# A change to a kernel

A Trainium2 kernel in raw Bass. Each change is traced through the code before it is run; then its result is given, and at the end why.

## The inputs

From the reference program:

~~~python
kernel_name = 'mk_adaln_d1_jaxref_r4_e3b618'
_drawn_inputs = setup_inputs
def setup_inputs(seed: int=0):
    np.random.seed(seed)
    _w = jnp.asarray
    def _L0_attn_setup():
        import jax, jax.numpy as jnp
        import numpy as np
        import math
        HIDDEN = 256
        key = jax.random.key(seed)
        kx, kq, kk, kv = jax.random.split(key, 4)
        B, S, H = (4, 1024, HIDDEN)
        scale = 1.0 / math.sqrt(H)
        x = jax.random.normal(kx, (B, S, H), dtype=jnp.float32)
        Wq = jax.random.normal(kq, (H, H), dtype=jnp.float32) * scale
        Wk = jax.random.normal(kk, (H, H), dtype=jnp.float32) * scale
        Wv = jax.random.normal(kv, (H, H), dtype=jnp.float32) * scale
        return {'x': x, 'Wq': Wq, 'Wk': Wk, 'Wv': Wv}
    _L0_attn_in = _L0_attn_setup()
    def _L0_ffn_setup():
        import jax, jax.numpy as jnp
        import numpy as np
        from jax import lax
        D = 256
        E = 8
        F = 1024
        TOP_K = 2
        key = jax.random.key(seed)
        ks = jax.random.split(key, 8)
        s = 0.02
        return {'x': jax.random.normal(ks[0], (4, 512, D), dtype=jnp.float32), 'gate_w': jax.random.normal(ks[1], (D, E), dtype=jnp.float32) * s, 'gate_b': jnp.zeros((E,), dtype=jnp.float32), 'w1': jax.random.normal(ks[2], (E, D, F), dtype=jnp.float32) * s, 'b1': jnp.zeros((E, F), dtype=jnp.float32), 'w2': jax.random.normal(ks[3], (E, F, D), dtype=jnp.float32) * s, 'b2': jnp.zeros((E, D), dtype=jnp.float32)}
    _L0_ffn_in = _L0_ffn_setup()
    _L0_c = _w((lambda *s: np.random.randn(*s).astype(np.float32) * 0.05)(8, 256))
    _L0_wmod = _w((lambda *s: np.random.randn(*s).astype(np.float32) * 0.05)(256, 6 * 256) * 256 ** (-0.5))
    _d = {'L0_attn_x': _L0_attn_in['x'], 'L0_attn_Wq': _L0_attn_in['Wq'], 'L0_attn_Wk': _L0_attn_in['Wk'], 'L0_attn_Wv': _L0_attn_in['Wv'], 'L0_ffn_gate_w': _L0_ffn_in['gate_w'], 'L0_ffn_gate_b': _L0_ffn_in['gate_b'], 'L0_ffn_w1': _L0_ffn_in['w1'], 'L0_ffn_b1': _L0_ffn_in['b1'], 'L0_ffn_w2': _L0_ffn_in['w2'], 'L0_ffn_b2': _L0_ffn_in['b2'], 'L0_c': _L0_c, 'L0_wmod': _L0_wmod}
    _x0 = _d['L0_attn_x']
    _d['L0_attn_x'] = jax.random.normal(jax.random.fold_in(jax.random.key(seed), 1), (8, 512, 256), dtype=_x0.dtype)
    del _x0
    return _d
def setup_inputs(seed=0):
    import zlib
    import numpy as np
    out = dict(_drawn_inputs(seed))
    spreads = {'L0_ffn_gate_b': (0.0, 0.49), 'L0_ffn_b1': (0.0, 0.8), 'L0_ffn_b2': (0.0, 0.45)}
    factors = {'L0_ffn_w1': 2.913, 'L0_ffn_w2': 2.717}
    for name, (base, spread) in spreads.items():
        noise = np.random.default_rng([zlib.crc32(name.encode()), seed]).standard_normal(out[name].shape)
        drawn = base * np.exp(spread * noise) if base else spread * noise
        out[name] = jnp.asarray(drawn.astype(out[name].dtype))
    for name, factor in factors.items():
        out[name] = (out[name] * factor).astype(out[name].dtype)
    return out
~~~

## The kernel

This version passes the check below. Parts that the changes do not touch are left out, as marked.

~~~python
from contextlib import ExitStack
import concourse.bass as bass
from concourse import mybir
from concourse.alu_op_type import AluOpType as ALU
F32 = mybir.dt.float32
F32R = mybir.dt.float32r
BF16 = mybir.dt.bfloat16
I32 = mybir.dt.int32
U32 = mybir.dt.uint32
ACT = mybir.ActivationFunctionType
AX = mybir.AxisListType
P = 128
B, S, D = 8, 512, 256
NB = S // P
KD = D // P
E, F = 8, 1024
KF = F // P
# ... lines 18 to 30 stand in the diff
        self.val, self.half, self.pair = val, half, pair
    def next(self):
# ... lines 33 to 35 left out
def wait(eng, sem, count):
    if isinstance(count, int) and count <= 0:
        return
    eng.wait_ge(sem, count + 1)
def start(eng, *sems):
    for sem in sems:
        eng.sem_inc(sem, 1)
class Chain:
    def __init__(self, eng, sem, per, times):
        self.eng, self.sem, self.per, self.base, self.n = eng, sem, per, times * per, 0
    def so_far(self):
        return self.sem, self.base + self.n
    def step(self, ins):
        self.n += 1
        assert self.n <= self.per
        ins.then_inc(self.sem, 1)
# ... lines 52 to 63 left out
def there(b, more=0):
# ... lines 65 to 71 left out
def layer(nc, x, Wq, Wk, Wv, gate_w, gate_b, w1, b1, w2, b2, c, wmod, out):
    ctx = ExitStack()
    with ctx:
        def sb(name, shape, dt=F32, where=ctx):
            return where.enter_context(nc.sbuf_tensor(name, shape, dt))
        def sem(name):
            return ctx.enter_context(nc.semaphore(name))
        lists = nc.dram_tensor("lists", [E * CAP, ROW], F32).ap()
        modd = nc.dram_tensor("modd", [B, 6 * D], F32).ap()
        xb = x.rearrange("b (i p) d -> b p i d", p=P)
        outb = out.rearrange("b (i p) d -> b p i d", p=P)
# ... lines 83 to 90 stand in the diff
        w1h, w1l, w2h, w2l = [], [], [], []
        def expert_weights(n, where):
            w1h.append(sb(f"w1h{n}", [P, KD, F], F32R, where))
            w1l.append(sb(f"w1l{n}", [P, KD, F], F32R, where))
# ... lines 95 to 101 stand in the diff
        with ExitStack() as zero:
            wmod_s = sb("wmod_s", [P, KD, 6 * D], F32, zero)
            wq_s = sb("wq_s", [P, KD, D], F32, zero)
            wk_s = sb("wk_s", [P, KD, D], F32, zero)
            wv_s = sb("wv_s", [P, KD, D], F32, zero)
# ... lines 107 to 166 left out
        before = s1("before", [P, NB + 1, E], BF16)
# ... lines 168 to 177 left out
        cnt = s1("cnt", [1, 4, E])
        cnti = s1("cnti", [1, 2, E], I32)
# ... lines 180 to 182 left out
        xt = sb("xt", [P, TB, D])
        aux = sb("aux", [P, TB, AUX])
        aux_i = aux[:, :, :].bitcast(I32)
        xth = sb("xth", [P, KD, TT], F32R)
        xtl = sb("xtl", [P, KD, TT], F32R)
# ... lines 188 to 199 stand in the diff
        setup_pe = sem("setup_pe")
        setup_act = sem("setup_act")
        setup_dve = sem("setup_dve")
        mod_out = sem("mod_out")
        xa_in = [sem(f"xa_in{n}") for n in range(2)]
        xr_in = [sem(f"xr_in{n}") for n in range(2)]
        mb_in = [sem(f"mb_in{n}") for n in range(2)]
        gb_in = [sem(f"gb_in{n}") for n in range(2)]
        x1_out = [sem(f"x1_out{n}") for n in range(2)]
        scattered = [sem(f"scattered{n}") for n in range(2)]
        rows_free = sem("rows_free")
        mt_ready = sem("mt_ready")
        l1a, l1b, l2a, l2b = sem("l1a"), sem("l1b"), sem("l2a"), sem("l2b")
        l1_act, l2_act = sem("l1_act"), sem("l2_act")
        xn_ready = sem("xn_ready")
        t_done = sem("t_done")
        h_full = sem("h_full")
        h_hi, h_lo = sem("h_hi"), sem("h_lo")
        q_done, q_hi, q_lo = sem("q_done"), sem("q_hi"), sem("q_lo")
        v_done, v_hi, v_lo = sem("v_done"), sem("v_hi"), sem("v_lo")
        s_done, neg_max, p_exp = sem("s_done"), sem("neg_max"), sem("p_exp")
        pt_done, pt_hi, pt_lo = sem("pt_done"), sem("pt_hi"), sem("pt_lo")
        o_done, r_inv, o_scaled = sem("o_done"), sem("r_inv"), sem("o_scaled")
        x1_ready = sem("x1_ready")
        h2_mid, h2_ready = sem("h2_mid"), sem("h2_ready")
        gt_done, g_full = sem("gt_done"), sem("g_full")
        lg_done, lg_read = sem("lg_done"), sem("lg_read")
        ra_s, rb_s, rc_s = sem("ra_s"), sem("rb_s"), sem("rc_s")
        el_done = sem("el_done")
        ps_done, ps_read = sem("ps_done"), sem("ps_read")
        cnt_done, tab_s = sem("cnt_done"), sem("tab_s")
        passed = sem("passed")
# ... lines 232 to 247 stand in the diff
        block = ctx.enter_context(nc.Block())
        def phase_over(eng):
            eng.wait_ge(over, 4)
        def tile_range(eng, e):
            def load(col, low, high):
# ... lines 253 to 258 stand in the diff
            eng.sem_inc(passed, 1)
        @block.sync
        def _(sp):
            for dst, src in (
                (c_s[:, :], c),
                (wmod_s[:, :, :], wmod.rearrange("(j p) n -> p j n", p=P)),
                (wq_s[:, :, :], Wq.rearrange("(j p) h -> p j h", p=P)),
# ... lines 266 to 291 stand in the diff
                  .then_inc(xr_in[b.half], 16)
                sp.dma_start(mb[b.half][:, :, :].rearrange("p m d -> p (m d)"),
                             at(modd, b.val)[:, 2 * D:5 * D].rearrange("a d -> (a d)").partition_broadcast(P)).then_inc(mb_in[b.half], 16)
            def load_gb(b):
                sp.dma_start(rows[:, b.half * NB:(b.half + 1) * NB, GB:GB + D],
                             at(modd, b.val)[:, 5 * D:6 * D].rearrange("a d -> (a d)").partition_broadcast(P)
                             .unsqueeze(1).to_broadcast([P, NB, D])).then_inc(gb_in[b.half], 16)
            def iteration(k, a, b, g):
                if k is None:
                    load_batch(a)
                    load_gb(a.next())
                    wait(sp, xn_ready, NB)
                    load_xa(a.next().next())
                    return
                if there(k, 3):
                    wait(sp, xn_ready, NB * (k.val + 2))
                    load_xa(k.next().next().next())
                if g is not None:
                    wait(sp, rows_free, g.val)
                    load_gb(g)
                if a is not None:
                    if g is not None:
                        wait(sp, h2_ready, NB * (g.val + 1))
                        sp.wait_ge(x1_out[g.half], 16 * (g.pair + 1))
                    load_batch(a)
                if b is not None:
                    wait(sp, x1_ready, NB * (b.val + 1))
# ... lines 319 to 355 stand in the diff
            pool.memset(trib[:, :], 0.0).then_inc(consts, 1)
            pool.memset(onesb[:, :], 1.0).then_inc(consts, 1)
            pool.wait_ge(consts, 5)
            pool.affine_select(out=ident[:, :], in_=ident[:, :], compare_op=ALU.not_equal, fill=1.0,
                               base=0, pattern=[[-1, P]], channel_multiplier=1).then_inc(consts, 1)
            pool.affine_select(out=identb[:, :], in_=identb[:, :], compare_op=ALU.not_equal, fill=1.0,
                               base=0, pattern=[[-1, P]], channel_multiplier=1).then_inc(consts, 1)
            pool.affine_select(out=maskb[:, :], in_=maskb[:, :], compare_op=ALU.is_ge, fill=MASKED,
                               base=0, pattern=[[-1, P]], channel_multiplier=1).then_inc(consts, 1)
            pool.affine_select(out=trib[:, :], in_=trib[:, :], compare_op=ALU.is_ge, fill=1.0,
                               base=0, pattern=[[-1, P]], channel_multiplier=1).then_inc(consts, 1)
# ... lines 367 to 370 left out
            pool.memset(rows[:, :, RW:ROW], 0.0).then_inc(iotas, 1)
            pool.memset(pad[:, :, :], 0.0).then_inc(iotas, 1)
            pool.memset(rows[:, NB:2 * NB, 0:D], 0.0).then_inc(iotas, 1)
            pool.memset(slots[1][:, :, :], E * CAP).then_inc(iotas, 1)
            pool.wait_ge(iotas, 6)
# ... lines 376 to 387 stand in the diff
                wait(pool, s_done, NB * (b.val - 1))
                pool.tensor_tensor(hl[b.half][:, :, :], hf[:, :, :], hh[b.half][:, :, :].bitcast(F32),
                                   ALU.subtract).then_inc(h_lo, 1)
            def residual(b, i):
                wait(pool, o_scaled, NB * b.val + i + 1)
                if i == 0:
                    pool.wait_ge(xr_in[b.half], 16 * (b.pair + 1))
                pool.tensor_tensor(xr[b.half][:, i, :], xr[b.half][:, i, :], ob[:, i, :], ALU.add) \
                    .then_inc(x1_ready, 1)
            def scatter_begin(b):
                wait_alone(pool, (rc_s, RC * (b.val + 1)), (rb_s, RB * (b.val + 1)),
                           (h2_ready, NB * (b.val + 1)))
                wait_alone(pool, (gb_in[b.half], 16 * (b.pair + 1 + b.half)))
            def scatter(b, i):
                for pick in range(2):
                    pool.indirect_dma_start(
                        lists, bass.IndirectOffsetOnAxis(ap=slots[b.half][:, pick, i:i + 1], axis=0),
                        rows[:, b.half * NB + i, :], None, bounds_check=E * CAP - 1, oob_is_err=False) \
                        .then_inc(scattered[b.half], 16)
# ... lines 407 to 413 stand in the diff
                    scatter_begin(gone)
# ... lines 415 to 422 left out
                        scatter(gone, 2 + i)
# ... lines 424 to 429 stand in the diff
            for i in range(NB):
                scatter(last, i)
            for half in range(2):
# ... lines 433 to 468 stand in the diff
            def seed(b, sem_in, per, buf, sem_out):
                wait(act, sem_in, per * (b.val + 1))
                act.activation(buf[:, 1, :], buf[:, 0, :], ACT.Ln, bias=0.0).then_inc(sem_out, 1)
                wait(act, sem_out, 2 * b.val + 1)
                act.activation(buf[:, 2, :], buf[:, 1, :], ACT.Exp, scale=-0.5).then_inc(sem_out, 1)
            def normalise(b):
                wait(act, l1b, L1B * (b.val + 1))
                act.wait_ge(xa_in[b.half], 16 * (b.pair + 1))
                wait(act, t_done, b.val - 1)
                for i in range(NB):
                    act.activation(xn[b.half][:, i, :], xa[b.half][:, i, :], ACT.Identity,
                                   bias=mean1[:, i:i + 1], scale=r1[:, i:i + 1]).then_inc(xn_ready, 1)
            def hT(b):
                wait(act, mt_ready, b.val + 1)
                wait(act, t_done, b.val + 1)
                wait(act, h_lo, b.val)
# ... lines 485 to 491 left out
            def exps(b, i):
                wait(act, neg_max, NB * b.val + i + 1)
                wait(act, pt_done, NB * b.val + i - 1)
                act.activation(pr[i % 2][:, 0:(i + 1) * P], ps[:, BANK_S + i % 2, 0:(i + 1) * P], ACT.Exp,
                               bias=nmax[:, i:i + 1], accum_out=rsum[:, i:i + 1]).then_inc(p_exp, 1)
            def probs_hi(b, i):
                wait(act, pt_done, NB * b.val + i + 1)
                wait(act, o_done, NB * b.val + i - 1)
                act.activation(pth[i % 2][:, 0:i + 1, :],
                               ps[:, BANK_P, 0:(i + 1) * P].rearrange("p (j q) -> p j q", q=P),
                               ACT.Copy).then_inc(pt_hi, 1)
            def queries_hi(b, m):
                wait(act, q_done, KD * b.val + m + 1)
                wait(act, s_done, NB * (b.val - 1))
                act.activation(qh[b.half][:, m, :], ps[:, BANK_QA + m, :], ACT.Copy).then_inc(q_hi, 1)
            def values_hi(b, p):
                wait(act, v_done, 2 * b.val + p + 1)
                wait(act, o_done, NB * (b.val - 1))
                act.activation(vh[b.half][:, 2 * p:2 * p + 2, :],
                               ps[:, BANK_QA + p, :].rearrange("p (i d) -> p i d", i=2), ACT.Copy).then_inc(v_hi, 1)
            def h2T(b):
                wait(act, gt_done, b.val + 1)
                wait(act, lg_done, b.val)
                for j in range(KD):
                    act.activation(h2f[:, j, :], ps[:, BANK_T + j, :], ACT.Copy).then_inc(g_full, 1)
            def exp_gap(b):
# ... lines 518 to 523 stand in the diff
                    normalise(a)
                    seed(a.next(), l1a, L1A, ln1, l1_act)
# ... lines 526 to 558 left out
                if a is not None:
                    values_hi(a, 0)
# ... lines 561 to 566 stand in the diff
            act.sem_inc(over, 1)
            phase_over(act)
            def tokens_hi(n):
                wait(act, x_done, n)
# ... lines 571 to 596 stand in the diff
            ch.step(dve.tensor_copy(cT[:, :, :], ps[:, 0, 0:KD * B].rearrange("p (j b) -> p j b", j=KD)))
            dve.wait_ge(setup_act, 1)
            ch.step(dve.tensor_scalar(ecT[:, :, :], ecT[:, :, :], 1.0, None, ALU.add))
            ch.done()
            ch.step(dve.reciprocal(ecT[:, :, :], ecT[:, :, :]))
# ... lines 602 to 604 left out
            dve.wait_ge(setup_pe, 2)
# ... lines 606 to 620 left out
            dve.wait_ge(setup_pe, 3)
            ch.step(dve.tensor_copy(modT[:, :, :], ps[:, 6, 0:4 * B].rearrange("p (m b) -> p m b", b=B)))
            dve.wait_ge(setup_pe, 4)
            m_ps = ps[:, 2, :].rearrange("p (j h) -> p j h", j=KD)
            ch.step(dve.tensor_scalar(mh[:, :, :], m_ps, 1.0 / 16, None, ALU.mult))
            ch.done()
            ch.step(dve.scalar_tensor_tensor(ml[:, :, :], m_ps, 1.0 / 16, mh[:, :, :].bitcast(F32),
                                             ALU.mult, ALU.subtract))
            wv_ps = ps[:, 1, :].rearrange("p (j o) -> p j o", j=KD)
# ... lines 630 to 648 stand in the diff
                wait_alone(dve, chain.so_far())
# ... lines 650 to 652 left out
                chain.step(dve.tensor_scalar(ln[:, 0, :], mv[:, :, 1], EPS, None, ALU.add))
# ... lines 654 to 659 left out
            def norm1_a(b):
                wait(dve, xn_ready, NB * b.val)
                dve.wait_ge(xa_in[b.half], 16 * (b.pair + 1))
# ... lines 663 to 776 left out
            def iteration(k, a, b, g):
                more = there(a, 1)
                if k is None:
# ... lines 780 to 784 left out
                    for m in range(KD):
# ... lines 786 to 792 stand in the diff
                if b is not None:
# ... lines 794 to 827 left out
                    scale_out(b, 3)
# ... lines 829 to 834 stand in the diff
            tc.step(dve.tensor_copy(cnt[:, 0, :], ps[0:1, BANK_S, 0:E]))
            tc.done()
            tc.step(dve.tensor_scalar(cnti[:, 0, :], cnt[:, 0, :], float(TT - 1), None, ALU.add))
            tc.step(dve.tensor_tensor(tab[:, 17:17 + E], cnt[:, 0, :], ecap[0:1, 0, :], ALU.add))
# ... lines 839 to 845 stand in the diff
            tc.done()
            tc.step(dve.tensor_copy(tab[:, 1:1 + E], cnt[:, 2, :]))
            tc.step(dve.tensor_tensor(cnt[:, 3, :], cnt[:, 2, :], cnt[:, 1, :], ALU.subtract))
            tc.done()
            tc.step(dve.scalar_tensor_tensor(tab[:, 9:9 + E], cnt[:, 3, :], -float(TT), ecap[0:1, 0, :],
                                             ALU.mult, ALU.add))
# ... lines 852 to 911 stand in the diff
                    mm = pe.matmul(ps[0:B, 3 + n, :], cT[:, j, :], wmod_s[:, j, n * 512:(n + 1) * 512],
                                   start=(j == 0), stop=(j == KD - 1))
            mm.then_inc(setup_pe, 1)
# ... lines 915 to 923 left out
            for n in range(2):
                for j in range(KD):
                    mm = pe.transpose(ps[:, 6, (n * KD + j) * B:(n * KD + j + 1) * B],
# ... lines 927 to 1067 left out
            def tile_T(n):
                pe.wait_ge(xt_in, 16 * n + 16)
                for s in range(TB):
                    for j in range(KD):
# ... lines 1072 to 1085 stand in the diff
                    wait(pe, x_lo, g + 1)
                if j >= 4:
                    wait(pe, g_act, KF * g + j - 3)
                for n in range(KD):
                    mm = three(ps[:, BANK_H + j % 4, 0:TT], w1h[half][:, n, cols], w1l[half][:, n, cols],
                               xth[:, n, :], xtl[:, n, :], n == 0, n == KD - 1)
# ... lines 1092 to 1120 stand in the diff
_INS = ["L0_attn_x", "L0_attn_Wq", "L0_attn_Wk", "L0_attn_Wv", "L0_ffn_gate_w", "L0_ffn_gate_b",
        "L0_ffn_w1", "L0_ffn_b1", "L0_ffn_w2", "L0_ffn_b2", "L0_c", "L0_wmod"]
# ... lines 1123 to 1136 left out
~~~

## The check

Each version is built for the chip and then run in the instruction-level simulator with its race detector on. The run must end, and the outputs must be finite and agree with the reference within bounds. A version can fail by a data race, a semaphore race, a deadlock, NaN or inf, wrong values, a read of memory that it has not written, or a refusal by the build. The simulator fills memory that was never written with NaN and refuses most reads of bytes that still belong to an earlier tile.

## Change 1, to the kernel above

~~~diff
--- before.py
+++ after.py
@@ -18,13 +18,14 @@
 NT = B * S
 TT = 256
 TB = TT // P
-CAP = NT + TT
-TILES = 2 * NT // TT + E
+CAP = NT + 2 * TT
+TILES = 2 * NT // TT + 2 * E
 GB, RW, ID, ROW = D, 2 * D, 2 * D + E, 2 * D + 2 * E
 AUX = ROW - D
 FAR = 1 << 20
 EPS = 1e-5
 MASKED = -3.0e38
+CHUNKS = 4
 LAG = 4
 class Batch:
     def __init__(self, val, half, pair):
@@ -83,8 +84,8 @@
         out_rows = out.rearrange("b s d -> (b s) d")
         ident = sb("ident", [P, P])
         pad = sb("pad", [P, TB, ROW])
-        rows80 = sb("rows80", [E * KF + E * KD, P])
-        biasT = sb("biasT", [P, E * KF + E * KD])
+        rows64 = sb("rows64", [E * KF, P])
+        biasT = sb("biasT", [P, E * KF])
         tab = sb("tab", [1, 32], I32)
         stage1 = sb("stage1", [P, KD, F])
         stage2 = sb("stage2", [P, KF, D])
@@ -95,7 +96,8 @@
             w2h.append(sb(f"w2h{n}", [P, KF, D], F32R, where))
             w2l.append(sb(f"w2l{n}", [P, KF, D], F32R, where))
         expert_weights(0, ctx)
-        bcur = [sb(f"bcur{n}", [P, KF + KD]) for n in range(2)]
+        bcur = [sb(f"bcur{n}", [P, KF]) for n in range(2)]
+        b2row = [sb(f"b2row{n}", [P, D]) for n in range(2)]
         one = ExitStack()
         def s1(name, shape, dt=F32):
             return sb(name, shape, dt, one)
@@ -188,12 +190,12 @@
         gf = sb("gf", [P, KF, TT])
         gh = sb("gh", [P, KF, TT], F32R)
         gl = sb("gl", [P, KF, TT], F32R)
-        yT = sb("yT", [P, KD, TT])
         ysc = sb("ysc", [P, TB, D])
-        wcur = sb("wcur", [P, TB, 1])
+        gcur = sb("gcur", [P, TB, D])
+        num = [sb(f"num{n}", [P, TB], I32) for n in range(2)]
         ps = ctx.enter_context(nc.psum_tensor("ps", [P, 8, 512], F32))
         BANK_T, BANK_QA, BANK_QB, BANK_S, BANK_P, BANK_O = 0, 2, 3, 4, 6, 7
-        BANK_H, BANK_Y, BANK_X, BANK_YT = 0, 4, 6, 7
+        BANK_H, BANK_Y, BANK_X = 0, 4, 6
         w_in = sem("w_in")
         consts = sem("consts")
         iotas = sem("iotas")
@@ -232,16 +234,18 @@
         over = sem("over")
         pad_out = sem("pad_out")
         st_in = sem("st_in")
-        w_hi, w_lo = sem("w_hi"), sem("w_lo")
-        b_cur, w_cur = sem("b_cur"), sem("w_cur")
+        w_hi = sem("w_hi")
+        w1_lo, w2_lo = sem("w1_lo"), sem("w2_lo")
+        b_cur, b2_in = sem("b_cur"), sem("b2_in")
         xt_in, aux_in = sem("xt_in"), sem("aux_in")
         x_done = sem("x_done")
         x_hi, x_lo = sem("x_hi"), sem("x_lo")
         m1_done, g_act, g_hi, g_lo = sem("m1_done"), sem("g_act"), sem("g_hi"), sem("g_lo")
-        m2_done, y_act, yt_done, y_sc = sem("m2_done"), sem("y_act"), sem("yt_done"), sem("y_sc")
+        m2_done, y_sum, y_sc = sem("m2_done"), sem("y_sum"), sem("y_sc")
+        aux_read = sem("aux_read")
         added = sem("added")
         y_free = sem("y_free")
-        dma_sems = [*xa_in, *xr_in, *mb_in, *gb_in, *x1_out, *scattered, added, aux_in, xt_in, st_in]
+        dma_sems = [*xa_in, *xr_in, *mb_in, *gb_in, *x1_out, *scattered, added, aux_in, xt_in, st_in, b2_in]
         clear = sem("clear")
         L1A, L1B, L2A, L2B, RA, RB, RC = 9, 4, 9, 3, 18, 6, 6
         N_TAB = 10
@@ -253,6 +257,18 @@
                 at = tab[0:1, col:col + 1] if isinstance(col, int) else tab[0:1, bass.ds(col, 1)]
                 return eng.value_load(at, min_val=low, max_val=high)
             return load(e + 0, 0, TILES - 1), load(e + 1, 1, TILES), load(e + 9, 0, E * CAP)
+        def at(ap, v):
+            return ap[bass.ds(v, 1)]
+        def load_stage(eng, e):
+            eng.dma_start(stage1[:, :, :], at(w1, e).rearrange("a (j p) f -> p (a j) f", p=P)).then_inc(st_in, 16)
+            eng.dma_start(stage2[:, :, :], at(w2, e).rearrange("a (j p) d -> p (a j) d", p=P)).then_inc(st_in, 16)
+        def load_b2(eng, e, half):
+            eng.dma_start(b2row[half][:, :], at(b2, e).rearrange("a d -> (a d)").partition_broadcast(P)) \
+               .then_inc(b2_in, 16)
+        def chunk1(half, c):
+            return half[:, :, c * F // CHUNKS:(c + 1) * F // CHUNKS]
+        def chunk2(half, c):
+            return half[:, c * KF // CHUNKS:(c + 1) * KF // CHUNKS, :]
         def wait_alone(eng, *waits):
             for sm, n in waits:
                 (eng.wait_ge if any(sm is d for d in dma_sems) else lambda *w: wait(eng, *w))(sm, n)
@@ -266,26 +282,21 @@
                 (wk_s[:, :, :], Wk.rearrange("(j p) h -> p j h", p=P)),
                 (wv_s[:, :, :], Wv.rearrange("(j p) h -> p j h", p=P)),
                 (gw[:, :, :], gate_w.rearrange("(j p) e -> p j e", p=P)),
-                (rows80[0:E * KF, :], b1.rearrange("e (j p) -> (e j) p", p=P)),
-                (rows80[E * KF:E * (KF + KD), :], b2.rearrange("e (j p) -> (e j) p", p=P)),
+                (rows64[:, :], b1.rearrange("e (j p) -> (e j) p", p=P)),
             ):
                 sp.dma_start(dst, src).then_inc(w_in, 16)
             for i in range(NB):
                 sp.dma_start(gbias[:, i, :], gate_b.partition_broadcast(P)).then_inc(w_in, 16)
-            def at(ap, v):
-                return ap[bass.ds(v, 1)]
             def load_xa(b):
                 sp.dma_start(xa[b.half][:, :, :], at(xb, b.val).rearrange("a p i d -> p (a i) d")) \
                   .then_inc(xa_in[b.half], 16)
-            def load_stage(e):
-                sp.dma_start(stage1[:, :, :], at(w1, e).rearrange("a (j p) f -> p (a j) f", p=P)).then_inc(st_in, 16)
-                sp.dma_start(stage2[:, :, :], at(w2, e).rearrange("a (j p) d -> p (a j) d", p=P)).then_inc(st_in, 16)
             first = Batch(0, 0, 0)
             load_xa(first)
             load_xa(first.next())
             wait(sp, setup_dve, SETUP_MODS)
             sp.dma_start(modd, mods[:, :, :].rearrange("b m d -> b (m d)")).then_inc(mod_out, 16)
-            load_stage(0)
+            load_stage(sp, 0)
+            load_b2(sp, 0, 0)
             sp.wait_ge(mod_out, 16)
             def load_batch(b):
                 sp.dma_start(xr[b.half][:, :, :], at(xb, b.val).rearrange("a p i d -> p (a i) d")) \
@@ -319,37 +330,43 @@
                     sp.dma_start(at(outb, b.val).rearrange("a p i d -> p (a i) d"), xr[b.half][:, :, :]) \
                       .then_inc(x1_out[b.half], 16)
             over_batches(sp, iteration)
-            wait(sp, w_lo, 2)
-            load_stage(1)
+            wait(sp, w1_lo, CHUNKS)
+            wait(sp, w2_lo, CHUNKS)
+            load_stage(sp, 1)
+            wait(sp, tab_s, N_TAB)
+            with sp.Fori(0, E) as e:
+                end = sp.value_load(tab[0:1, bass.ds(e + 17, 1)], min_val=0, max_val=E * CAP - 2 * TT)
+                for n in range(2):
+                    sp.dma_start(lists[bass.ds(end + n * TT, TT), :].rearrange("(s p) c -> p s c", p=P),
+                                 pad[:, :, :]).then_inc(pad_out, 16)
             phase_over(sp)
             for half in range(2):
                 sp.wait_ge(x1_out[half], 16 * (B // 2))
                 sp.wait_ge(scattered[half], 16 * 2 * NB * (B // 2 + half))
-            with sp.Fori(0, E) as e:
-                end = sp.value_load(tab[0:1, bass.ds(e + 17, 1)], min_val=0, max_val=E * CAP - TT)
-                sp.dma_start(lists[bass.ds(end, TT), :].rearrange("(s p) c -> p s c", p=P), pad[:, :, :]) \
-                  .then_inc(pad_out, 16)
-            sp.wait_ge(pad_out, 16 * E)
+            sp.wait_ge(pad_out, 32 * E)
             def load_xt(row):
                 sp.dma_start(xt[:, :, :], lists[bass.ds(row, TT), 0:D].rearrange("(s p) d -> p s d", p=P)) \
                   .then_inc(xt_in, 16)
+            def load_tile(g, base):
+                row = nc.s_assert_within(sp.snap(g * TT + base), 0, E * CAP - TT,
+                                         skip_runtime_bounds_check_because="a list's tiles lie within it")
+                wait(sp, x_done, g)
+                load_xt(row)
+                wait(sp, aux_read, (TB + 1) * g)
+                sp.dma_start(aux[:, :, :], lists[bass.ds(row, TT), D:ROW].rearrange("(s p) d -> p s d", p=P)) \
+                  .then_inc(aux_in, 16)
             def expert(e, half, later):
                 lo, hi, base = tile_range(sp, e)
-                with sp.Fori(lo, hi) as g:
-                    row = nc.s_assert_within(sp.snap(g * TT + base), 0, E * CAP - TT,
-                                             skip_runtime_bounds_check_because="a list's tiles lie within it")
-                    wait(sp, x_done, g)
-                    load_xt(row)
-                if later == 2:
-                    wait(sp, w_lo, 2 * e + 4)
-                    load_stage(e + 2)
+                load_tile(lo, base)
+                with sp.Fori(lo + 1, hi) as g:
+                    load_tile(g, base)
             over_experts(sp, expert)
             total = sp.value_load(tab[0:1, E:E + 1], min_val=E, max_val=TILES)
             wait(sp, x_done, total)
             load_xt(0)
         @block.gpsimd
         def _(pool):
-            start(pool, h_lo, x1_ready, w_lo, rows_free, y_free)
+            start(pool, h_lo, x1_ready, w2_lo, rows_free, y_free)
             pool.memset(ident[:, :], 0.0).then_inc(consts, 1)
             pool.memset(maskb[:, :], 0.0).then_inc(consts, 1)
             pool.memset(identb[:, :], 0.0).then_inc(consts, 1)
@@ -376,12 +393,10 @@
             pool.iota(numbers[:, :], [[P, 2 * NB]], base=-2 * S, channel_multiplier=1).then_inc(iotas, 1)
             pool.iota(pad[:, :, :].bitcast(I32)[:, :, ID], [[0, TB]], base=FAR, channel_multiplier=0).then_inc(iotas, 1)
             pool.tensor_scalar(ecap[:, :, :], ecap[:, :, :], float(CAP), 0.0, ALU.mult, ALU.add).then_inc(iotas, 1)
-            def split_rest(e, half):
-                wait(pool, w_hi, 2 * (e + 1))
-                pool.tensor_tensor(w1l[half][:, :, :], stage1[:, :, :], w1h[half][:, :, :].bitcast(F32),
-                                   ALU.subtract).then_inc(w_lo, 1)
-                pool.tensor_tensor(w2l[half][:, :, :], stage2[:, :, :], w2h[half][:, :, :].bitcast(F32),
-                                   ALU.subtract).then_inc(w_lo, 1)
+            def split_rest(e, half, c):
+                wait(pool, w_hi, 2 * CHUNKS * e + CHUNKS + c + 1)
+                pool.tensor_tensor(chunk2(w2l[half], c), chunk2(stage2, c), chunk2(w2h[half], c).bitcast(F32),
+                                   ALU.subtract).then_inc(w2_lo, 1)
             def hT_rest(b):
                 wait(pool, h_hi, KD * (b.val + 1))
                 wait(pool, h_full, KD * (b.val + 1))
@@ -407,7 +422,6 @@
             def iteration(k, a, b, g):
                 if k is None:
                     hT_rest(a)
-                    split_rest(0, 0)
                     return
                 gone = g.prev() if g is not None else None
                 if gone is not None:
@@ -424,6 +438,9 @@
                 if gone is not None:
                     wait_alone(pool, (scattered[gone.half], 16 * 2 * NB * (gone.pair + 1 + gone.half)))
                     pool.sem_inc(rows_free, 1)
+                if a is None and b is not None:
+                    for c in range(CHUNKS):
+                        split_rest(0, 0, c)
             over_batches(pool, iteration)
             last = Batch(B - 1, (B - 1) % 2, (B - 1) // 2)
             scatter_begin(last)
@@ -433,36 +450,40 @@
                 pool.wait_ge(scattered[half], 16 * 2 * NB * (B // 2 + half))
             pool.engine_nop().then_inc(over, 1)
             phase_over(pool)
-            pool.wait_ge(clear, 5)
-            pool.wait_ge(pad_out, 16 * E)
+            pool.wait_ge(clear, 3)
             for half in range(2):
                 pool.wait_ge(x1_out[half], 16 * (B // 2))
             def add_rows(g):
                 wait_alone(pool, (y_sc, 2 * g + 2))
                 for s in range(TB):
                     pool.indirect_dma_start(
-                        out_rows, bass.IndirectOffsetOnAxis(ap=aux_i[:, s, ID - D:ID - D + 1], axis=0),
+                        out_rows, bass.IndirectOffsetOnAxis(ap=num[1][:, s:s + 1], axis=0),
                         ysc[:, s, :], None, compute_op=ALU.add, bounds_check=NT - 1, oob_is_err=False) \
                         .then_inc(added, 16)
+            def rows_added(g):
                 wait_alone(pool, (added, 32 * g + 32))
                 pool.sem_inc(y_free, 1)
             def expert(e, half, later):
                 lo, hi, base = tile_range(pool, e)
+                add_rows(lo)
                 if later:
-                    wait(pool, m2_done, lo)
-                    split_rest(e + 1, 1 - half)
-                with pool.Fori(lo, hi) as g:
-                    row = nc.s_assert_within(pool.snap(g * TT + base), 0, E * CAP - TT,
-                                             skip_runtime_bounds_check_because="a list's tiles lie within it")
+                    split_rest(e + 1, 1 - half, 0)
+                    split_rest(e + 1, 1 - half, 1)
+                rows_added(lo)
+                if later:
+                    split_rest(e + 1, 1 - half, 2)
+                    split_rest(e + 1, 1 - half, 3)
+                with pool.Fori(lo + 1, hi) as g:
                     add_rows(g)
-                    pool.dma_start(aux[:, :, :], lists[bass.ds(row, TT), D:ROW]
-                                   .rearrange("(s p) d -> p s d", p=P)).then_inc(aux_in, 16)
+                    rows_added(g)
             over_experts(pool, expert)
             total = pool.value_load(tab[0:1, E:E + 1], min_val=E, max_val=TILES)
             add_rows(total)
+            rows_added(total)
         @block.scalar
         def _(act):
-            start(act, xn_ready, h_hi, h_full, q_hi, v_hi, p_exp, pt_hi, g_full, el_done, l1_act, l2_act, x_hi, g_act, y_act)
+            start(act, xn_ready, h_hi, h_full, q_hi, v_hi, p_exp, pt_hi, g_full, el_done, l1_act, l2_act, w_hi,
+                  x_hi, g_act)
             act.preload_act_table_set("natural_log_exp_and_others")
             wait(act, setup_dve, 1)
             act.activation(ecT[:, :, :], cT[:, :, :], ACT.Exp, scale=-1.0).then_inc(setup_act, 1)
@@ -518,6 +539,9 @@
                 wait(act, ra_s, RA * (b.val + 1))
                 wait(act, rb_s, RB * b.val)
                 act.activation(el[:, :], dl[:, :], ACT.Exp).then_inc(el_done, 1)
+            def round_weights(e, half, c):
+                chunk, stage, hi = (chunk1, stage1, w1h[half]) if c < CHUNKS else (chunk2, stage2, w2h[half])
+                act.activation(chunk(hi, c % CHUNKS), chunk(stage, c % CHUNKS), ACT.Copy).then_inc(w_hi, 1)
             def iteration(k, a, b, g):
                 if k is None:
                     seed(a, l1a, L1A, ln1, l1_act)
@@ -561,6 +585,10 @@
                     values_hi(a, 1)
                 if g is not None:
                     exp_gap(g)
+                if a is None and b is not None:
+                    act.wait_ge(st_in, 32)
+                    for c in range(2 * CHUNKS):
+                        round_weights(0, 0, c)
             over_batches(act, iteration)
             act.preload_act_table_set("gelu_and_others")
             wait(act, el_done, B)
@@ -571,26 +599,38 @@
                 act.activation(xth[:, :, :], ps[:, BANK_X, :].rearrange("p (j t) -> p j t", j=KD), ACT.Copy) \
                    .then_inc(x_hi, 1)
             tokens_hi(1)
+            def tile(g, half, more):
+                for j in range(KF):
+                    wait(act, m1_done, KF * g + j + 1)
+                    act.activation(gf[:, j, :], ps[:, BANK_H + j % 4, 0:TT], ACT.Gelu,
+                                   bias=bcur[half][:, j:j + 1]).then_inc(g_act, 1)
+                    more(j)
+                tokens_hi(g + 2)
             def expert(e, half, later):
                 lo, hi, base = tile_range(act, e)
                 wait(act, b_cur, e + 1)
-                with act.Fori(lo, hi) as g:
-                    for j in range(KF):
-                        wait(act, m1_done, KF * g + j + 1)
-                        act.activation(gf[:, j, :], ps[:, BANK_H + j % 4, 0:TT], ACT.Gelu,
-                                       bias=bcur[half][:, j:j + 1]).then_inc(g_act, 1)
-                    tokens_hi(g + 2)
-                    wait(act, m2_done, g + 1)
-                    wait(act, yt_done, g + 1)
-                    for j in range(KD):
-                        act.activation(yT[:, j, :], ps[:, BANK_Y + j, 0:TT], ACT.Identity,
-                                       bias=bcur[half][:, KF + j:KF + j + 1]).then_inc(y_act, 1)
+                def split(j):
+                    if later:
+                        if j == 0:
+                            act.wait_ge(st_in, 32 * (e + 2))
+                            wait(act, m2_done, lo)
+                        round_weights(e + 1, 1 - half, j)
+                tile(lo, half, split)
+                if later:
+                    wait(act, y_sum, lo + 1)
+                    load_b2(act, e + 1, 1 - half)
+                if later == 2:
+                    wait(act, w1_lo, CHUNKS * (e + 2))
+                    wait(act, w2_lo, CHUNKS * (e + 2))
+                    load_stage(act, e + 2)
+                with act.Fori(lo + 1, hi) as g:
+                    tile(g, half, lambda j: None)
             over_experts(act, expert)
         @block.vector
         def _(dve):
             start(dve, setup_dve, tab_s, mt_ready, l1a, l1b, l2a, l2b, q_lo, v_lo, neg_max, pt_lo, r_inv, o_scaled,
-                       h2_mid, h2_ready, lg_read, ra_s, rb_s, rc_s, ps_read, w_hi, b_cur, w_cur, x_lo, g_hi,
-                       g_lo, y_sc)
+                       h2_mid, h2_ready, lg_read, ra_s, rb_s, rc_s, ps_read, w1_lo, b_cur, x_lo, g_hi,
+                       g_lo, y_sum, y_sc, aux_read)
             ch = Chain(dve, setup_dve, 64, 0)
             dve.wait_ge(consts, 9)
             dve.wait_ge(setup_pe, 1)
@@ -630,19 +670,19 @@
             ch.step(dve.tensor_copy(wvh[:, :, :], wv_ps))
             ch.done()
             ch.step(dve.tensor_tensor(wvl[:, :, :], wv_ps, wvh[:, :, :].bitcast(F32), ALU.subtract))
-            ch.step(dve.tensor_copy(biasT[:, :], ps[:, 0, 16:16 + E * (KF + KD)]))
+            ch.step(dve.tensor_copy(biasT[:, :], ps[:, 0, 16:16 + E * KF]))
             ch.step(dve.memset(before[:, NB, :], 0.0))
             ch.step(dve.memset(unit[:, :], 1.0))
             ch.done()
             assert ch.n == SETUP_ALL, ch.n
             dve.wait_ge(iotas, 9)
-            def prepare(e, half):
-                dve.tensor_scalar(bcur[half][:, 0:KF], biasT[:, bass.ds(e * KF, KF)], 0.0, None, ALU.add)
-                dve.tensor_scalar(bcur[half][:, KF:KF + KD], biasT[:, bass.ds(e * KD + E * KF, KD)], 0.0, None,
-                                  ALU.add).then_inc(b_cur, 1)
-                dve.wait_ge(st_in, 32 * (e + 1))
-                dve.tensor_copy(w1h[half][:, :, :], stage1[:, :, :]).then_inc(w_hi, 1)
-                dve.tensor_copy(w2h[half][:, :, :], stage2[:, :, :]).then_inc(w_hi, 1)
+            def biases(e, half):
+                dve.tensor_scalar(bcur[half][:, :], biasT[:, bass.ds(e * KF, KF)], 0.0, None, ALU.add) \
+                   .then_inc(b_cur, 1)
+            def split_rest(e, half, c):
+                wait(dve, w_hi, 2 * CHUNKS * e + c + 1)
+                dve.tensor_tensor(chunk1(w1l[half], c), chunk1(stage1, c), chunk1(w1h[half], c).bitcast(F32),
+                                  ALU.subtract).then_inc(w1_lo, 1)
             def spread(b, xin, st, mv, ln, chain):
                 for i in range(NB):
                     chain.step(dve.bn_stats(st[:, i, :], xin[b.half][:, i, :]))
@@ -786,7 +826,7 @@
                         queries_lo(a, m)
                     for p in range(2):
                         values_lo(a, p)
-                    prepare(0, 0)
+                    biases(0, 0)
                     return
                 if a is not None:
                     mod_columns(a)
@@ -829,6 +869,9 @@
                 if g is not None:
                     route_b(g)
                     route_c(g)
+                if a is None and b is not None:
+                    for c in range(CHUNKS):
+                        split_rest(0, 0, c)
             over_batches(dve, iteration)
             tc = Chain(dve, tab_s, N_TAB, 0)
             dve.wait_ge(cnt_done, 1)
@@ -839,7 +882,7 @@
             tc.done()
             tc.step(dve.tensor_scalar(cnti[:, 1, :], cnti[:, 0, :], TT.bit_length() - 1, None, ALU.logical_shift_right))
             tc.done()
-            tc.step(dve.tensor_scalar(cnt[:, 1, :], cnti[:, 1, :], 1.0, None, ALU.max))
+            tc.step(dve.tensor_scalar(cnt[:, 1, :], cnti[:, 1, :], 2.0, None, ALU.max))
             tc.done()
             tc.step(dve.tensor_tensor_scan(cnt[:, 2, :], unit[:, :], cnt[:, 1, :], 0.0, ALU.mult, ALU.add))
             tc.step(dve.memset(tab[:, 0:1], 0))
@@ -852,60 +895,71 @@
             tc.done()
             dve.sem_inc(over, 1)
             phase_over(dve)
-            dve.memset(yT[:, :, :], 0.0).then_inc(clear, 1)
-            dve.memset(aux[:, :, :], 0.0).then_inc(clear, 1)
-            dve.memset(wcur[:, :, :], 0.0).then_inc(clear, 1)
+            dve.memset(gcur[:, :, :], 0.0).then_inc(clear, 1)
+            dve.memset(b2row[1][:, :], 0.0).then_inc(clear, 1)
+            dve.memset(num[0][:, :], FAR).then_inc(clear, 1)
             dve.wait_ge(clear, 3)
-            for s in range(TB):
-                dve.memset(aux_i[:, s, ID - D:ID - D + 1], FAR).then_inc(clear, 1)
-            dve.wait_ge(clear, 5)
             def tokens_lo(n):
                 wait(dve, x_hi, n)
                 dve.tensor_tensor(xtl[:, :, :], ps[:, BANK_X, :].rearrange("p (j t) -> p j t", j=KD),
                                   xth[:, :, :].bitcast(F32), ALU.subtract).then_inc(x_lo, 1)
             tokens_lo(1)
-            def weigh_before(g):
-                wait(dve, yt_done, g + 1)
-                wait(dve, w_cur, g)
+            def weigh_before(g, half):
+                wait(dve, m2_done, g)
                 wait(dve, y_free, g)
+                y = ps[:, BANK_Y:BANK_Y + TB, 0:D]
+                dve.tensor_tensor(ysc[:, :, :], y, b2row[half][:, :].unsqueeze(1).to_broadcast([P, TB, D]), ALU.add) \
+                   .then_inc(y_sum, 1)
+                dve.tensor_copy(num[1][:, :], num[0][:, :]).then_inc(y_sc, 1)
+                wait(dve, y_sum, g + 1)
+                dve.tensor_tensor(ysc[:, :, :], ysc[:, :, :], gcur[:, :, :], ALU.mult).then_inc(y_sc, 1)
+            def weights_of(g, e):
+                dve.wait_ge(aux_in, 16 * g + 16)
                 for s in range(TB):
-                    dve.scalar_tensor_tensor(ysc[:, s, :], ps[:, BANK_YT, s * D:(s + 1) * D], wcur[:, s, :],
-                                             aux[:, s, 0:D], ALU.mult, ALU.mult).then_inc(y_sc, 1)
+                    dve.tensor_scalar(gcur[:, s, :], aux[:, s, 0:D], aux[:, s, bass.ds(e + (RW - D), 1)], None,
+                                      ALU.mult).then_inc(aux_read, 1)
+                dve.tensor_copy(num[0][:, :], aux_i[:, :, ID - D]).then_inc(aux_read, 1)
+            def tile(g, e, more):
+                for j in range(KF):
+                    wait(dve, g_act, KF * g + j + 1)
+                    dve.tensor_copy(gh[:, j, :], gf[:, j, :]).then_inc(g_hi, 1)
+                    wait(dve, g_hi, KF * g + j + 1)
+                    dve.tensor_tensor(gl[:, j, :], gf[:, j, :], gh[:, j, :].bitcast(F32), ALU.subtract) \
+                       .then_inc(g_lo, 1)
+                    if j == 0:
+                        weights_of(g, e)
+                    else:
+                        more(j)
+                tokens_lo(g + 2)
             def expert(e, half, later):
                 lo, hi, base = tile_range(dve, e)
-                if later:
-                    wait(dve, y_act, KD * lo)
-                    prepare(e + 1, 1 - half)
-                with dve.Fori(lo, hi) as g:
-                    for j in range(KF):
-                        wait(dve, g_act, KF * g + j + 1)
-                        dve.tensor_copy(gh[:, j, :], gf[:, j, :]).then_inc(g_hi, 1)
-                        wait(dve, g_hi, KF * g + j + 1)
-                        dve.tensor_tensor(gl[:, j, :], gf[:, j, :], gh[:, j, :].bitcast(F32), ALU.subtract) \
-                           .then_inc(g_lo, 1)
-                        if j == 2:
-                            weigh_before(g)
-                    tokens_lo(g + 2)
-                    dve.wait_ge(aux_in, 16 * g + 16)
-                    dve.tensor_scalar(wcur[:, :, :], aux[:, :, bass.ds(e + (RW - D), 1)], 0.0, None, ALU.add) \
-                       .then_inc(w_cur, 1)
+                dve.wait_ge(b2_in, 16 * (e + 1))
+                weigh_before(lo, 1 - half)
+                def split(j):
+                    if later and j == 1:
+                        biases(e + 1, 1 - half)
+                    if later and 2 <= j < 2 + CHUNKS:
+                        split_rest(e + 1, 1 - half, j - 2)
+                tile(lo, e, split)
+                with dve.Fori(lo + 1, hi) as g:
+                    weigh_before(g, half)
+                    tile(g, e, lambda j: None)
             over_experts(dve, expert)
             total = dve.value_load(tab[0:1, E:E + 1], min_val=E, max_val=TILES)
-            weigh_before(total)
+            weigh_before(total, 1)
         @block.tensor
         def _(pe):
             start(pe, t_done, q_done, v_done, s_done, pt_done, o_done, gt_done, lg_done, ps_done, x_done,
-                      m1_done, m2_done, yt_done)
+                  m1_done, m2_done)
             def three(out_, wh, wl, xh, xl, start, stop):
                 pe.matmul(out_, wh, xh, start=start, stop=False)
                 pe.matmul(out_, wh, xl, start=False, stop=False)
                 return pe.matmul(out_, wl, xh, start=False, stop=stop)
             pe.wait_ge(consts, 9)
-            pe.wait_ge(w_in, 16 * (8 + NB))
+            pe.wait_ge(w_in, 16 * (7 + NB))
             for j in range(KD):
                 pe.transpose(ps[:, 0, j * B:(j + 1) * B], c_s[:, j * P:(j + 1) * P], ident[0:B, 0:B])
-            rb80 = E * (KF + KD)
-            pe.transpose(ps[:, 0, 16:16 + rb80], rows80[:, :], ident[0:rb80, 0:rb80]).then_inc(setup_pe, 1)
+            pe.transpose(ps[:, 0, 16:16 + E * KF], rows64[:, :], ident[0:E * KF, 0:E * KF]).then_inc(setup_pe, 1)
             wait(pe, setup_dve, SETUP_SILU)
             for n in range(3):
                 for j in range(KD):
@@ -1072,14 +1126,6 @@
                         mm = pe.transpose(ps[:, BANK_X, j * TT + s * P:j * TT + (s + 1) * P],
                                           xt[:, s, j * P:(j + 1) * P], ident[:, :])
                 mm.then_inc(x_done, 1)
-            def result_T(g):
-                wait(pe, y_act, KD * g)
-                wait(pe, y_sc, TB * g)
-                for s in range(TB):
-                    for j in range(KD):
-                        mm = pe.transpose(ps[:, BANK_YT, s * D + j * P:s * D + (j + 1) * P],
-                                          yT[:, j, s * P:(s + 1) * P], ident[:, :])
-                mm.then_inc(yt_done, 1)
             def up(g, j, half):
                 cols = slice(j * P, (j + 1) * P)
                 if j == 0:
@@ -1092,29 +1138,28 @@
                 mm.then_inc(m1_done, 1)
             def down(g, j, half):
                 wait(pe, g_lo, KF * g + j + 1)
-                for n in range(KD):
-                    cols = slice(n * P, (n + 1) * P)
-                    mm = three(ps[:, BANK_Y + n, 0:TT], w2h[half][:, j, cols], w2l[half][:, j, cols],
-                               gh[:, j, :], gl[:, j, :], j == 0, j == KF - 1)
+                if j == 0:
+                    wait(pe, y_sum, g + 1)
+                for s in range(TB):
+                    y, tok = ps[:, BANK_Y + s, 0:D], slice(s * P, (s + 1) * P)
+                    pe.matmul(y, gh[:, j, tok], w2h[half][:, j, :], start=(j == 0), stop=False)
+                    pe.matmul(y, gh[:, j, tok], w2l[half][:, j, :], start=False, stop=False)
+                    mm = pe.matmul(y, gl[:, j, tok], w2h[half][:, j, :], start=False, stop=(j == KF - 1))
                 if j == KF - 1:
                     mm.then_inc(m2_done, 1)
             tile_T(0)
             def expert(e, half, later):
                 lo, hi, base = tile_range(pe, e)
-                wait_alone(pe, (w_lo, 2 * e + 2))
+                wait_alone(pe, (w1_lo, CHUNKS * (e + 1)), (w2_lo, CHUNKS * (e + 1)))
                 with pe.Fori(lo, hi) as g:
                     for j in range(KF):
                         up(g, j, half)
-                        if j == 1:
-                            result_T(g)
                         if j >= LAG:
                             down(g, j - LAG, half)
                     tile_T(g + 1)
                     for j in range(KF - LAG, KF):
                         down(g, j, half)
             over_experts(pe, expert)
-            total = pe.value_load(tab[0:1, E:E + 1], min_val=E, max_val=TILES)
-            result_T(total)
 SETUP_SILU = 4
 SETUP_MODS = SETUP_SILU + 3 + 8
 SETUP_ALL = SETUP_MODS + 8
~~~

### Trace

1. Hunks in order.
- Constants: `CAP` 4608, `TILES` 48, `CHUNKS` 4.
- `rows64`, `biasT` and `bcur` lose the b2 part; `b2row[2]` is new.
- `yT` and `wcur` go; `gcur`, `num[2]` come; `BANK_YT` goes.
- Semaphores: `w_lo` becomes `w1_lo`/`w2_lo`; `b2_in`, `y_sum`, `aux_read` are new; `w_cur`, `y_act`, `yt_done` go.
- SP: seven setup loads, b2 load, pads moved before `phase_over`, `aux` loads taken over from Pool.
- Pool: splits w2 in chunks; `add_rows` and `rows_added` separate; indices from `num[1]`.
- ACT: rounds weights, loads b2 and later stages; the y activation goes.
- DVE: w1 split, new `weigh_before`, `weights_of`, minimum of 2 tiles per expert.
- PE: `down` yields token-major y in banks 4 and 5; `result_T` goes.

2. Setup. The list holds c, wmod, wq, wk, wv, gw, rows64: 7 loads plus NB, matching `16 * (7 + NB)`. The transpose fills columns 16 to 80 of bank 0, and DVE copies exactly `E * KF` = 64. Closed.

3. Space. Before `one`, growth is 2048 bytes less 64 and 16. After it, `gcur` replaces `yT` byte for byte, and `num` adds a few bytes. Growth is about 2 KiB; the phase-one total cannot be formed because its allocations are left out.

4. Started semaphores. `wait` asks for count+1. `w_hi` is started by ACT, `w1_lo`, `y_sum`, `aux_read` by DVE, `w2_lo` by Pool. `b2_in` and `clear` use plain `wait_ge`, or 16s. Each compute one has a single incrementing engine. Consistent.

5. Weight counts. ACT gives 8 `w_hi` per expert: w1 chunks first, then w2. DVE waits `8e + c + 1`, Pool `8e + 4 + c + 1`. For expert 1, c = 3, that is 12 and 16, the right chunks. PE waits 4(e+1) of both low parts. `load_stage(act, e + 2)` waits 4(e+2) of both, so every subtract from the stage has ended, and each waited for ACT's rounding. `st_in` at `32 * (e + 2)` is the full sum issued then, so the shared-semaphore hazard of partial DMA counts does not arise.

6. Weight overwrite. Does rounding of expert e+1 into `1 - half` meet PE still reading expert e-1? At j = 0 ACT waits `m2_done` to lo, which is the end of tile lo-1. DVE and Pool follow through `w_hi`. `biases` at j = 1 follows `g_act` of tile lo, so ACT's earlier reads of that `bcur` are over.

7. Expert 0's split runs under `a is None and b is not None`. The body of `over_batches` is left out; the arguments describe one draining pass for the last b. There ACT waits only for `st_in` 32, loaded in setup, so DVE and Pool cannot be stuck behind it.

8. The pads move before the scatter waits. Are `pad`'s bytes written? DVE waited `iotas` 9, which includes the ID iota of `pad`, before the table steps, and SP waits `tab_s` N_TAB. Do the pads meet the last batch's scatters in DRAM? Scatter rows lie below e*4608 + cnt; pads cover cnt to cnt+511 of the same list. With cnt at most 4096 the end is 4608, inside the list. Disjoint bytes. Whether the detector uses true row addresses for indirect writes is not printed; the existing scatters are issued several at once into the same `lists` operand, which fits true addresses. Reads of `lists` wait for both `scattered` and `pad_out` 256 = 32*8.

9. Tile counts. `max(…, 2.0)` gives 512 rows at cnt = 0, and 512 pad rows follow. For cnt = 513 three tiles end at row 768, below 1025. The sum is at most 32 + 16 = 48. Each `Fori(lo + 1, hi)` has a trip at least.

10. `aux`. `weights_of` makes 3 increments; SP waits `(TB + 1) * g`, so aux(g) is loaded after tile g-1 was read. DVE waits `16 * g + 16`. SP needs tile g-1's j = 0 before aux(g), and DVE needs aux(g) only at j = 0 of tile g: no cycle. `aux[:, s, ds]` is a [P,1] pointer scalar with a register offset. The Trainium skill allows a [P,1] operand but does not say whether its address may come from a register; a small residue stays.

11. First `weigh_before(0, 1)`. It reads banks 4 and 5, columns 0:256, with nothing from `down` yet. Are they never-written PSUM? The tuple gives BANK_S = 4, and `exps` reads `ps[:, BANK_S + i % 2, 0:(i + 1) * P]` over all partitions: i = 2 covers 384 columns of bank 4, i = 3 covers 512 of bank 5. So both were written; even a mask of -3.0e38 is finite. `b2row[1]` and `gcur` are zero behind `clear` 3; the product is zero, and `num[0]` = FAR drops the rows at the bounds check. Closed.

12. PSUM and `ysc` in steady state. `weigh_before(g)` waits `m2_done` g, reads both banks, and increments `y_sum` to g+1. PE's `down(g, 0)` waits exactly `y_sum` g+1. So the bank collision is excluded. Pool waits `y_sc` 2g+2, the number copy and the product. The next write of `ysc` and `num[1]` waits `y_free` g+1, after `added` 32g+32.

13. Same-engine reads on DVE. The product waits `y_sum`. But `gcur` and `num[0]`, written at j = 0 of tile g-1, are read in `weigh_before(g)` with no wait on `aux_read`; the Trainium skill's VectorE page says a read after a write needs a semaphore. Later `g_hi` waits, for j = 1 to 7, observe later instructions of the strict-FIFO queue, and `m2_done` follows `g_lo` of those. Hence the writes have ended.

14. Removed waits. ACT no longer waits `m2_done` at the end of a tile. May it overwrite `gf[:, 0]` early? Its next Gelu waits `m1_done` of the next tile; PE issued that `up` after `down(…, 7)`, which waited the whole of `g_lo`. MATMULs complete in program order, so `gf`, `gh`, `gl` and the H banks are covered the same way.

15. `down` shapes: stationary `gh[:, j, tok]` is 128 hidden by 128 tokens, moving `w2h[:, j, :]` is 128 by 256, output 128 by 256 in one bank. `start` comes once per bank, on j = 0. All operands are F32R; the three products are hi·hi, hi·lo, lo·hi. The bias and gate now apply along columns, through broadcast `b2row` and `gcur`: (y + b2)·gate·weight, the same value.

16. b2 rows. `weigh_before(lo, 1 - half)` uses expert e-1's row; ACT overwrites it only after `y_sum` lo+1. DVE waits `16 * (e + 1)` before its own. The last call uses row 1, expert 7. Right.

17. Boundary deadlock. Pool waits `w_hi` inside tile lo between its DMA and `rows_added`; ACT reaches chunk 7 after Gelu 7, needing `up` 7, `g_act`, and `down` 0 to 2 with `y_sum` lo+1, already given. DVE's split at j = 5 needs chunk 3 only. `y_free` lo+1 is needed only at tile lo+1. No cycle.

18. Phase memory. DVE now writes `gcur` and `num[0]` right after `phase_over`, while the last `x1_out` need not have ended. `ysc` lies where `yT` was, `gcur` where the old `ysc` was, `num` where `wcur` was; the first and last places were already written then. A 4096-byte `xr` half touching the 2048-byte middle would touch a neighbour too, so no new kind of overlap appears.

19. Weighing. No fault is found. The riskiest new access is the first PSUM read of banks 4 and 5, closed by the score tiles in `exps`. Residues are the early pads against scatters and the register-addressed scalar. The forecast is a pass.

Verdict before the run: it passes the check (chance of passing: 75 in 100).

### Result

The version passed the check.

## Why change 1 passed

A near version deadlocked:

~~~text
DeadlockException: Deadlock detected!
simulate(): machine quiescent with 19 timeline(s) still parked — deadlock:
  The program has branches, so an instruction said to be still to come may never run.
  Core 0: PL is stuck at I-1038 (EventSemaphore, just after kernel.py:451): clear (Sem186) is 3 and must be >= 5. Everything found on this core that adds to it has run; DVE I-3782 (Memset, kernel.py:899) is the last in program order.
  Core 0: PE is stuck at I-5869 (Matmult, kernel.py:954): g_act (Sem177) is 9 and must be >= 10. ACT I-2023 (Activa
~~~

From that version to this one:

~~~diff
--- before.py
+++ after.py
@@ -451,5 +451,5 @@
             pool.engine_nop().then_inc(over, 1)
             phase_over(pool)
-            pool.wait_ge(clear, 5)
+            pool.wait_ge(clear, 3)
             for half in range(2):
                 pool.wait_ge(x1_out[half], 16 * (B // 2))
@@ -480,4 +480,5 @@
             total = pool.value_load(tab[0:1, E:E + 1], min_val=E, max_val=TILES)
             add_rows(total)
+            rows_added(total)
         @block.scalar
         def _(act):
~~~

The place that could most easily break is the Pool queue's gate into the expert phase. After `phase_over(dve)` the DVE now makes exactly three `clear` increments: `gcur`, `b2row[1]` and `num[0]`. The old loop over `TB`, which added two more, is gone with the `aux` clears. `clear` is not among the semaphores passed to `start`, so it ends at 3, and `pool.wait_ge(clear, 3)` is the line that keeps Pool moving.

The near version kept `pool.wait_ge(clear, 5)`. Its message says that `clear` "is 3 and must be >= 5" and that everything adding to it has run. That rule comes from the code and the message.

Pool then never issues `add_rows(0)`, raises `y_free` or splits expert 1's w2. `g_act` at 9 is the start plus eight Gelus of tile 0. PE needs 10, which is `up(1, 4)`. The message is cut before ACT's wait; likely ACT is held at `wait(act, w2_lo, CHUNKS * (e + 2))` before its second tile.

The other differing line, `rows_added(total)`, cannot cause that early stop. It makes Pool wait for the last tile's `added` DMAs.

The trace in hindsight. The forecast was right. Step 11 decided the first PSUM read: `BANK_S` is 4, and scores 2 and 3 cover 384 and 512 columns. It also counted `clear` 3, but for the DVE's own wait; no step tested Pool's `pool.wait_ge(clear, 3)`, where the near version stopped, nor the final `rows_added(total)`. Steps 5, 12, 16 and 17 recount correctly.

Step 7 rested on the left-out `over_batches`, step 8 partly on how the detector treats indirect rows, and step 18 on a guess about an unprinted SBUF layout. The pass settles those, and step 10's register-addressed scalar, for the build and the simulator only. Step 13's ordering without an `aux_read` wait was likewise accepted there; on the chip it is not run.

To carry over. When a change removes or adds increments of a one-time semaphore, recount its total and compare every engine's wait on it, including waits in another engine's block.
